# A change to a kernel

A Trainium2 kernel in raw Bass. Each change is traced through the code before it is run; then its result is given, and at the end why.

## The inputs

From the reference program:

~~~python
kernel_name = 'mk_prb_d4_jaxref_r8_532a94'
~~~

The reference program's inputs, by name, type and shape:

~~~text
L0_attn_x: float32 [4, 1024, 128]
L0_attn_W_qkv: float32 [128, 384]
L0_attn_b_qkv: float32 [384]
L0_attn_W_out: float32 [128, 128]
L0_attn_b_out: float32 [128]
L0_ffn_wqkv: float32 [2, 128, 1536]
L0_ffn_q_scale: float32 [2, 64]
L0_ffn_k_scale: float32 [2, 64]
L0_ffn_wo: float32 [2, 512, 128]
L0_ffn_ln_g: float32 [2, 128]
L0_ffn_ln_b: float32 [2, 128]
L0_ffn_w1: float32 [2, 128, 682]
L0_ffn_b1: float32 [2, 682]
L0_ffn_w2: float32 [2, 341, 128]
L0_ffn_b2: float32 [2, 128]
L1_attn_Wq: float32 [128, 128]
L1_attn_Wk: float32 [128, 128]
L1_attn_Wv: float32 [128, 128]
L1_attn_Wo: float32 [128, 128]
L1_ffn_gate_w: float32 [8, 128]
L1_ffn_w1: float32 [8, 128, 256]
L1_ffn_w2: float32 [8, 256, 128]
L1_ffn_w3: float32 [8, 128, 256]
L2_attn_w_qkv: float32 [384, 128]
L2_attn_w_gated: float32 [128, 128]
L2_attn_w_proj: float32 [128, 128]
L2_attn_gn_weight: float32 [128]
L2_attn_gn_bias: float32 [128]
L2_ffn_router_w: float32 [8, 128]
L2_ffn_gate_w: float32 [8, 128, 256]
L2_ffn_gate_b: float32 [8, 256]
L2_ffn_up_w: float32 [8, 128, 256]
L2_ffn_up_b: float32 [8, 256]
L2_ffn_down_w: float32 [8, 256, 128]
L2_ffn_down_b: float32 [8, 128]
L3_attn_Wq: float32 [128, 128]
L3_attn_bq: float32 [128]
L3_attn_Wdown: float32 [128, 32]
L3_attn_bdown: float32 [32]
L3_attn_Wup: float32 [32, 256]
L3_attn_bup: float32 [256]
L3_attn_Wout: float32 [128, 128]
L3_attn_bout: float32 [128]
L3_ffn_Wg: float32 [128, 8]
L3_ffn_We: float32 [128, 128]
L3_ffn_be: float32 [128]
~~~

## The kernel

This version passes the check below. Parts that the changes do not touch are left out, as marked.

~~~python
from contextlib import ExitStack
import numpy as np
import concourse.bass as bass
from concourse import mybir
ALU = mybir.AluOpType
ACT = mybir.ActivationFunctionType
AX = mybir.AxisListType
F32 = mybir.dt.float32
BF16 = mybir.dt.bfloat16
ds = bass.ds
P = 128
D = 128
BATCH, SEQ = 4, 1024
TOK = BATCH * SEQ
CH = 512
NCH = TOK // CH
TPB = SEQ // P
EPS = 1e-5
HEADS, HD = 16, 8
# ... lines 20 to 24 left out
class Scope:
# ... lines 26 to 33 left out
    def sb(self, name, shape, dt=F32):
        return self.ctx.enter_context(self.nc.sbuf_tensor(f"{self.name}_{name}", shape, dt))
    def ps(self, name, shape, dt=F32):
        return self.ctx.enter_context(self.nc.psum_tensor(f"{self.name}_{name}", shape, dt))
    def sem(self, name):
        self.sems.append(self.nc.alloc_semaphore(f"{self.name}_{name}"))
# ... lines 40 to 58 left out
def layernorm(nc, name, src, dst, tables, gain=None, shift=None):
    centre, average, eps_col, ident = tables
    CB = CH // P
    with ExitStack() as ctx:
# ... lines 63 to 72 left out
        with nc.Block() as block:
# ... lines 74 to 125 left out
            def _(dve):
# ... lines 127 to 129 left out
                def invert(n):
                    dve.wait_ge(rooted, n + 1)
                    nc.vector.reciprocal(rstd[:, n], std[:, n]).then_inc(inverted, 1)
# ... lines 133 to 148 left out
def narrow_attention(nc, name, w, c, xn, res, norm, routed, hall, wall):
# ... lines 150 to 163 left out
    for i in range(UNITS * NS):
        exp_base.append(exp_base[-1] + exps_of(i % NS))
        masked_base.append(masked_base[-1] + is_diagonal(i % NS))
    maxima = ([("row", g, qb) for g in range(2) for qb in range(4, TPB)] + [("two", g, 0) for g in range(2)]
              + [("three", g, qb) for g in range(2) for qb in (3, 7)] + [("one", 0, 0)]
# ... lines 169 to 175 stand in the diff
            plan[max(-1, u * NS - LEAD + n * 12 // NM)].append(("max", u, n))
        plan[max(-1, u * NS - 4)].append(("turn", u, 0))
        plan[u * NS + 7].append(("norm", u, 0))
        plan[u * NS + NS + 3].append(("norm", u, 1))
        if u % QUADS == QUADS - 1:
            plan[u * NS + NS + 5].append(("context", b, 0))
            plan[u * NS + NS + 6].append(("out", b, 0))
        if u % QUADS == 0 and b + 1 < BATCH:
# ... lines 184 to 205 stand in the diff
            read_before.append((who, counts[who]))
    def reads(job):
        return read_before[number[job]][1]
    with ExitStack() as ctx:
        s = Scope(nc, ctx, name)
        wqk, wv, wo = s.sb("wqk", [P, 2, D]), s.sb("wv", [P, D]), s.sb("wo", [P, D])
        ident, identb = s.sb("ident", [P, P]), s.sb("identb", [P, P], BF16)
# ... lines 213 to 219 left out
        rest = hall[:, TPB * HEADS * 32 + 2 * SEQ:].rearrange("p (a n) -> p a n", a=2)
# ... lines 221 to 230 left out
        inv = s.sb("inv", [P, 2, 4, 4])
# ... lines 232 to 247 left out
        with nc.Block() as block:
            @block.tensor
            def _(pe):
                def free_slot(job):
                    n = number[job]
                    if n >= 2:
                        who, count = read_before[n - 2]
# ... lines 255 to 291 left out
                def values(b):
                    sl = free_slot(("values", b, 0))
                    for kb in range(TPB):
                        mm = nc.tensor.matmul(ab[:, sl, kb // 4, kb % 4 * P:kb % 4 * P + P],
                                              xn[:, b * SEQ + kb * P:b * SEQ + kb * P + P], wv[:], start=True,
                                              stop=True, skip_group_check=True)
                    mm.then_inc(ab_full, 1)
# ... lines 299 to 322 left out
                def one_job(job, half):
# ... lines 324 to 329 left out
                    elif kind == "values":
                        values(a)
                    elif kind == "turn":
                        turn_maxima(a)
                    elif kind == "norm":
# ... lines 335 to 340 stand in the diff
                        routed.pe_count(a, ab[:, free_slot(job), 0], pe).then_inc(ab_full, 1)
                    elif kind == "turnx":
                        routed.pe_turn(a, ab[:, free_slot(job), 0]).then_inc(ab_full, 1)
# ... lines 344 to 346 left out
                def scores(i, u, t, e):
                    ch, kb = STEPS[t]
                    at = first_column(t)
# ... lines 350 to 360 left out
                def weigh(i):
                    u, t = divmod(i, NS)
                    ch, kb = STEPS[t]
                    at = first_column(t)
                    pe.wait_ge(exp_done, exp_base[i + 1])
                    if is_diagonal(t):
                        pe.wait_ge(masked, masked_base[i + 1])
                    if kb == 0 and 2 * u + ch:
                        pe.wait_ge(o_copied, 2 * u + ch)
                    for h in range(4):
                        mm = nc.tensor.matmul(ob[32 * h:32 * h + 32, at:CH],
                                              vq[u // QUADS % 2][:, kb, 4 * (u % QUADS) + h], pr[:, i % PRS, h, at:CH],
                                              start=kb == 0, stop=kb == 4 * ch + 3, skip_group_check=True)
                    mm.then_inc(pv_done, 1)
# ... lines 375 to 379 left out
                for i, u, t in steps():
                    if t == 0:
                        pe.wait_ge(m_landed, 32 * (u + 1))
                        if u % QUADS == 0:
                            pe.wait_ge(ab_read["act"], reads(("values", u // QUADS, 0)))
# ... lines 385 to 406 left out
            def _(act):
                def evacuate(job):
# ... lines 409 to 414 left out
                    elif kind == "proj":
# ... lines 416 to 419 left out
                        nc.scalar.activation(raw[:, i], got, ACT.Copy).then_inc(ab_read["act"], 1)
                    elif kind == "values":
# ... lines 422 to 424 left out
                        nc.scalar.activation(vq[b % 2][:, :, :, 0:HD], got.rearrange("p (t h d) -> p t h d", h=HEADS, d=HD),
                                             ACT.Copy).then_inc(ab_read["act"], 1)
                    else:
                        if b:
                            act.wait_ge(ab_full, number["out", b - 1, 0] + 1)
                        nc.scalar.activation(ctxf[:], got, ACT.Copy).then_inc(ab_read["act"], 1)
                def copy_sums(u, ch):
# ... lines 432 to 434 left out
                    nc.scalar.activation(osum[:, ch], ob[:], ACT.Copy).then_inc(o_copied, 1)
                evacuate(("proj", 0, 1))
                act.wait_ge(ab_read["act"], 1)
                nc.scalar.activation(part[:, 1, 0], raw[:, 1], ACT.Copy).then_inc(high0, 1)
                evacuate(("proj", 0, 0))
                act.wait_ge(ab_read["act"], 2)
                nc.scalar.activation(part[:, 0, 0], raw[:, 0], ACT.Copy).then_inc(high0, 1)
                act.wait_ge(rest0, 1)
                nc.scalar.activation(part[:, 1, 1, 0:CH], rest[:, 0], ACT.Copy).then_inc(mid0, 1)
                act.wait_ge(rest0, 2)
                nc.scalar.activation(part[:, 1, 1, CH:], rest[:, 1], ACT.Copy).then_inc(mid0, 1)
                act.wait_ge(rest0, 3)
                nc.scalar.activation(part[:, 0, 1, 0:CH], rest[:, 0], ACT.Copy).then_inc(mid0, 1)
# ... lines 448 to 453 stand in the diff
                        act.wait_ge(pv_done, i - PRS + 1)
                    for e in range(exps_of(t)):
# ... lines 456 to 460 left out
                        else:
                            nc.scalar.activation(
                                pr[:, i % PRS].rearrange("p (g j) n -> p g j n", j=2)[:, :, e, at:CH],
                                st[:, n % STB, 0:2 * (CH - at)].rearrange("p (g n) -> p g n", g=2), ACT.Exp,
                                scale=SCALE8).then_inc(exp_done, 1)
# ... lines 466 to 473 stand in the diff
                        copy_sums(u - 1, 1)
                copy_sums(UNITS - 1, 1)
                for i in range(UNITS * NS, UNITS * NS + 8):
                    for job in plan[i]:
# ... lines 478 to 480 left out
            def _(pool):
# ... lines 482 to 486 left out
                def split_maxima(u):
# ... lines 488 to 493 left out
                    nc.gpsimd.tensor_tensor(negrest[:], neg[:, sl], negpart[:, sl, :, 0],
                                            ALU.subtract).then_inc(neg_step, 1)
# ... lines 496 to 498 left out
                    nc.gpsimd.tensor_tensor(negpart[:, sl, :, 2], negrest[:], negpart[:, sl, :, 1],
                                            ALU.subtract).then_inc(neg_step, 1)
                def split(b, k):
# ... lines 502 to 504 left out
                    if k % 8 == 0:
                        pool.wait_ge(ab_read["act"], reads(("proj", b, i)))
# ... lines 507 to 511 left out
                    elif op == 1:
                        nc.gpsimd.tensor_tensor(rest[:, half], raw[:, i, cols], part[:, i, 0, cols],
                                                ALU.subtract).then_inc(split_step, 1)
                    elif op == 2:
                        nc.gpsimd.tensor_copy(part[:, i, 1, cols], rest[:, half]).then_inc(split_step, 1)
# ... lines 517 to 520 left out
                for i, u, t in steps():
                    at = first_column(t)
# ... lines 523 to 537 left out
            def _(dve):
# ... lines 539 to 553 left out
                def maximum(u, n):
                    kind, g, qb = maxima[n]
                    sl = number["max", u, n] % 2
                    top = tops[:, u % 2].rearrange("p (j g) n -> p j g n", g=2)
# ... lines 558 to 561 left out
                    elif kind == "three":
                        lo = qb * 8 + (0 if qb == 3 else 4)
# ... lines 564 to 595 left out
                def normalise(u, ch):
# ... lines 597 to 600 left out
                    nc.vector.reciprocal(inv[:, ch], got[:, :, :, HD]).then_inc(inverted, 1)
# ... lines 602 to 604 left out
                    nc.vector.tensor_tensor(ctxt[:, b % 2, 4 * ch:4 * ch + 4, 4 * q:4 * q + 4], got[:, :, :, 0:HD],
                                            inv[:, ch].rearrange("p t (h a) -> p t h a", a=1)
                                            .broadcast_to([P, 4, 4, HD]), ALU.mult).then_inc(ctx_ready, 1)
# ... lines 608 to 615 left out
                for i in sorted(plan):
                    for kind, a, n in plan[i]:
# ... lines 618 to 627 left out
                        elif kind in ("logits", "count"):
                            dve.wait_ge(ab_full, number[kind, a, n] + 1)
                            got = ab[:, number[kind, a, n] % 2, 0]
                            if kind == "logits":
                                routed.dve_tops(a, got, dve)
# ... lines 633 to 648 stand in the diff
                    for sl, l in enumerate(K_PART if i else Q_PART):
                        sp.dma_start(stacked[i, :, sl, :, b * SEQ:b * SEQ + SEQ], part[:, i, l]).then_inc(wrote, 16)
                def load(u):
# ... lines 652 to 689 left out
def headwise_attention(nc, name, w, c, xn, res, norm, latent=False):
    NB = TOK // P
    with ExitStack() as ctx:
# ... lines 693 to 698 left out
        ident = s.sb("ident", [P, P])
# ... lines 700 to 714 left out
        top = s.sb("top", [P, HEADS])
        less = s.sb("less", [P, 2, HEADS, HEADS])
        total, inv = s.sb("total", [P, HEADS]), s.sb("inv", [P, HEADS])
# ... lines 718 to 723 left out
        score, prob = sp_ps[:, 0], sp_ps[:, 1]
# ... lines 725 to 727 left out
        less_ready, ex_ready, summed, inverted = (s.sem("less_ready"), s.sem("ex_ready"), s.sem("summed"),
# ... lines 729 to 868 left out
                def weigh(i):
                    dve.wait_ge(ex_ready, i + 1)
                    nc.vector.tensor_reduce(total[:], ex_of(i), AX.X, ALU.add).then_inc(summed, 1)
                    dve.wait_ge(summed, i + 1)
                    nc.vector.reciprocal(inv[:], total[:]).then_inc(inverted, 1)
                    dve.wait_ge(inverted, i + 1)
                    if i >= 1:
                        dve.wait_ge(pv_ready, i)
                    nc.vector.tensor_tensor(prob, ex_of(i), over(inv), ALU.mult).then_inc(prob_ready, 1)
                    dve.wait_ge(prob_ready, i + 1)
                    if i >= 2:
                        dve.wait_ge(ct_full, i - 1)
                    pgh = prob.rearrange("p h (g a) -> p g h a", a=1).broadcast_to([P, HEADS, HEADS, HD])
                    vgd = (qkv[:, i % 4, 2 * D:3 * D].rearrange("p (g a d) -> p g a d", a=1, d=HD)
                           .broadcast_to([P, HEADS, HEADS, HD]))
                    nc.vector.tensor_tensor(pv[:, i % 2], pgh, vgd, ALU.mult).then_inc(pv_ready, 1)
# ... lines 885 to 906 left out
EXPERTS, HID = 8, 256
NBLK = TOK // P
def route(nc, name, gate, tables, xn, kind, rows, rows_f=None):
    CAP = TOK // EXPERTS
    wide = 1 if kind == "switch" else EXPERTS
    with ExitStack() as ctx:
# ... lines 913 to 916 left out
        prob, less, a, b2, hot1, hot2 = (field("prob"), field("less"), field("a"), field("b2"), field("hot1"),
                                         field("hot2"))
        hotb = field("hotb", BF16)
        top, inv = s.sb("top", [P, NBLK]), s.sb("inv", [P, NBLK])
        wt = s.sb("wt", [P, NBLK, wide])
        rest = s.sb("rest", [P, NBLK, wide])
# ... lines 923 to 926 left out
        logits, less_ready, exped, step = s.sem("logits"), s.sem("less_ready"), s.sem("exped"), s.sem("step")
# ... lines 928 to 932 left out
        with nc.Block() as block:
# ... lines 934 to 968 left out
            def _(dve):
# ... lines 970 to 1010 left out
                nc.vector.tensor_tensor(parts[:, :, 2], rest[:], parts[:, :, 1], ALU.subtract).then_inc(parted, 1)
GROUPS = [(0, 24), (24, 32)]
# ... lines 1013 to 1016 left out
WALL = 2 * HID + 2 * D + 4
class Routing:
    def __init__(self, nc, s, c, xn, gate, tables, ident, slots_x, biased):
        self.nc, self.xn, self.gate, self.ident, self.slots_x, self.biased = nc, xn, gate, ident, slots_x, biased
        self.rev, self.identb, self.tri, self.onesb = tables
        nt = max(hi - lo for lo, hi in GROUPS)
# ... lines 1023 to 1032 stand in the diff
        self.slot_base = s.sb("slot_base", [P, EXPERTS])
        self.slots_f, self.owner_f = s.sb("slots_f", [P, nt, 2]), s.sb("owner_f", [1, max(TILES)])
        self.slots = s.sb("slots", [P, NBLK, 2], mybir.dt.uint32)
        self.past = s.sb("past", [1, max(TILES), EXPERTS])
        self.owner = s.sb("owner", [1, TT], mybir.dt.int32)
        self.xt = s.sb("xt", [P, XTR, 4, P])
        self.less_ready, self.exped, self.step = s.sem("less_ready"), s.sem("exped"), s.sem("step")
# ... lines 1040 to 1044 left out
    def pe_logits(self, g, out):
        lo, hi = GROUPS[g]
        for i in range(lo, hi):
            at = (i - lo) * EXPERTS
# ... lines 1049 to 1051 left out
    def pe_count(self, g, out, pe):
        lo, hi = GROUPS[g]
# ... lines 1054 to 1057 left out
        for i in range(lo, hi):
            mm = self.nc.tensor.matmul(cnt[:, i - lo + 1:hi - lo + 1], self.onesb[:],
                                       self.hotb[:, i:i + 1].broadcast_to([P, hi - i, EXPERTS]), start=False,
                                       stop=i == hi - 1, skip_group_check=True)
        return mm
    def pe_turn(self, n, out):
        for j in range(4):
            mm = self.nc.tensor.transpose(out[:, j * P:j * P + P], self.xn[:, (4 * n + j) * P:(4 * n + j + 1) * P],
# ... lines 1066 to 1074 stand in the diff
        self.nc.scalar.activation(self.xt[:, n % XTR], got.rearrange("p (j n) -> p j n", n=P), ACT.Copy).then_inc(
            released, 1)
        act.wait_ge(released, count)
# ... lines 1078 to 1088 left out
    def dve_chained(self, instruction, dve):
        self.steps_done += 1
        instruction.then_inc(self.step, 1)
        dve.wait_ge(self.step, self.steps_done)
# ... lines 1093 to 1116 stand in the diff
        self.dve_chained(v.tensor_tensor(prob, a, self.dve_over(inv, nb), ALU.mult), dve)
        self.dve_first_max(g, prob, self.gates[:, b, 0], self.hot[:, b, 0], dve)
# ... lines 1119 to 1125 stand in the diff
        v.tensor_tensor(self.hotb[:, b], self.hot[:, b, 0], self.hot[:, b, 1], ALU.add).then_inc(self.hot_ready, 1)
        if self.biased:
            self.dve_chained(v.tensor_tensor(top, self.gates[:, b, 0], self.gates[:, b, 1], ALU.add), dve)
            self.dve_chained(v.tensor_scalar(top, top, 1e-9, None, ALU.add), dve)
            self.dve_chained(v.reciprocal(inv, top), dve)
            self.dve_chained(v.tensor_tensor(self.gates[:, b], self.gates[:, b],
# ... lines 1132 to 1139 stand in the diff
        lo, hi = GROUPS[g]
# ... lines 1141 to 1157 stand in the diff
    def dve_owner(self, g, dve):
        v, T = self.nc.vector, TILES[g]
        dve.wait_ge(self.slots_ready, g + 1)
        self.dve_chained(v.tensor_tensor(self.end[0:1], self.base[0:1], self.count[0:1], ALU.add), dve)
        self.dve_chained(v.tensor_tensor(self.past[:, 0:T, 0:EXPERTS - 1],
                                         self.iota[:, 0:T].broadcast_to([1, T, EXPERTS - 1]),
                                         self.end[0:1, 0:EXPERTS - 1].rearrange("p (a e) -> p a e", a=1)
                                         .broadcast_to([1, T, EXPERTS - 1]), ALU.is_ge), dve)
        self.dve_chained(v.tensor_reduce(self.owner_f[:, 0:T], self.past[:, 0:T, 0:EXPERTS - 1], AX.X, ALU.add), dve)
        v.tensor_copy(self.owner[:, FIRST[g]:FIRST[g + 1]], self.owner_f[:, 0:T]).then_inc(self.owner_ready, 1)
        dve.wait_ge(self.owner_ready, g + 1)
def experts(nc, name, w, res, routed, hall, slots_x, slots_y, biased):
# ... lines 1170 to 1181 left out
    with ExitStack() as ctx:
        s = Scope(nc, ctx, name)
        b2 = s.sb("b2", [P, EXPERTS * D]) if biased else None
        wall, ident = hall[:, 0:EXPERTS * WALL], routed.ident
        gates, slots, owner = routed.gates, routed.slots, routed.owner
# ... lines 1187 to 1203 left out
        with nc.Block() as block:
# ... lines 1205 to 1316 left out
            def _(dve):
# ... lines 1318 to 1350 left out
                def weigh(n):
                    dve.wait_ge(gathered[n], 128)
                    if n >= 1:
                        dve.wait_ge(comb_full, n)
                    for j in range(8):
                        i, k = 4 * n + j // 2, j % 2
                        ins = nc.vector.tensor_scalar(gated[:, j], yg[:, i, k], gates[:, i, k:k + 1], None, ALU.mult)
                    ins.then_inc(gated_done, 1)
# ... lines 1359 to 1443 left out
def retention(nc, name, w, c, xn, res, norm, routed, hall, wall):
    STEPS = 8
    JPB = 4 * STEPS
    PADDED = D + HD
    plan = {}
    for S in range(-STEPS, (BATCH + 1) * STEPS):
        b, i = divmod(S, STEPS)
        jobs = []
        if 0 <= b + 1 < BATCH:
            jobs += {0: [("qk", b + 1, 0), ("qk", b + 1, 1)], 1: [("qk", b + 1, 2), ("qk", b + 1, 3)],
                     2: [("qk", b + 1, 4), ("qk", b + 1, 5)], 3: [("qk", b + 1, 6), ("qk", b + 1, 7)],
                     4: [("v", b + 1, 0), ("v", b + 1, 1)], 5: [("kt", b + 1, 0), ("kt", b + 1, 1)],
                     6: [("kv", b + 1, 0), ("kv", b + 1, 1)]}.get(i, [])
        if 0 <= b - 1 < BATCH:
            jobs += {2: [("mean", b - 1, 0)], 4: [("var", b - 1, 0)], 5: [("gate", b - 1, 0)], 6: [("gate", b - 1, 1)],
                     7: [("out", b - 1, 0), ("out", b - 1, 1)]}.get(i, [])
# ... lines 1460 to 1470 stand in the diff
    for S in sorted(plan):
        for job in plan[S]:
# ... lines 1473 to 1478 left out
    with ExitStack() as ctx:
# ... lines 1480 to 1490 left out
        ident = s.sb("ident", [P, P])
# ... lines 1492 to 1519 left out
        with nc.Block() as block:
            @block.tensor
            def _(pe):
                def free_slot(job):
                    n = number[job]
                    if n >= 2:
                        who, count = read_by[n - 2]
                        pe.wait_ge(ab_read[who], count)
                    return n % 2
                def one_job(job):
# ... lines 1530 to 1537 left out
                    elif kind == "v":
                        for j in range(4):
                            at = b * SEQ + (4 * k + j) * P
# ... lines 1541 to 1590 left out
                def within(G):
# ... lines 1592 to 1597 left out
                    for j in range(4):
                        for i in range(4):
                            at = jj * D + 32 * i
# ... lines 1601 to 1612 left out
            def _(act):
                def evacuate(job):
# ... lines 1615 to 1619 left out
                    elif kind == "v":
# ... lines 1621 to 1626 left out
                        for jj in range(4):
                            at = jj * PADDED
# ... lines 1629 to 1698 left out
            def _(pool):
                nc.gpsimd.memset(state[:], 0.0).then_inc(preset, 1)
                nc.gpsimd.memset(v4[:, 0], 0.0).then_inc(preset, 1)
                for b in range(BATCH):
# ... lines 1703 to 1711 left out
                    nc.gpsimd.tensor_tensor(kdec[:], kr[:].rearrange("p (t n) -> p t n", n=P),
                                            dk[:].broadcast_to([P, TPB, P]), ALU.mult).then_inc(kdec_ready, 1)
                    pool.wait_ge(roped, b + 1)
                    if b:
                        pool.wait_ge(from_done, 2 * b)
                    nc.gpsimd.tensor_tensor(qdec[:], qr[:, b % 2].rearrange("p (t n) -> p t n", n=P),
                                            dq[:].broadcast_to([P, TPB, P]), ALU.mult).then_inc(qdec_ready, 1)
                    for n in {1: (0,), 2: (1, 2), 3: (3, 4, 5, 6, 7)}.get(b, ()):
                        for x in range(4):
                            routed.pool_scatter(4 * n + x, 0, pool)
                            routed.pool_scatter(4 * n + x, 1, pool)
            @block.sync
            def _(sp):
# ... lines 1725 to 1728 left out
            def _(dve):
                def evacuate(job):
# ... lines 1731 to 1748 left out
                    elif kind == "kv":
# ... lines 1750 to 1752 left out
                        nc.vector.tensor_tensor(kv[:, 4 * k:4 * k + m], ab[:, n % 2, 0:m],
                                                blockmask[:].broadcast_to([P, m, P]), ALU.mult).then_inc(ab_read["dve"], 1)
# ... lines 1755 to 1790 left out
                def invert(b):
                    dve.wait_ge(rooted, b + 1)
                    nc.vector.reciprocal(stat[:, 7:8], stat[:, 6:7]).then_inc(stat_step, 1)
                    dve.wait_ge(stat_step, b * STATS + 4)
                    nc.vector.tensor_tensor(stat[:, 8:9], stat[:, 7:8], gn[:, 0:1], ALU.mult).then_inc(stat_step, 1)
# ... lines 1796 to 1800 left out
                for S, b, i in steps():
# ... lines 1802 to 1808 left out
                    if S in route_at:
                        stage, g = route_at[S]
# ... lines 1811 to 1827 left out
def constants_retention(c):
    f = np.float32
    half = np.arange(0, HD, 2, dtype=f)
    inv = (1.0 / f(10000.0) ** (half / f(HD))).astype(f)
# ... lines 1832 to 1858 left out
WH, WD, WINDOW, DEPTH = 8, 64, 64, 2
INNER = WH * WD
# ... lines 1861 to 1878 left out
def window_attention(nc, name, w, c, ht, src, dst, meanwhile, blank=None):
    NB = TOK // P
    PAIRS = INNER // P
    with ExitStack() as ctx:
# ... lines 1883 to 1887 left out
        ident, identb = s.sb("ident", [P, P]), s.sb("identb", [P, P], BF16)
# ... lines 1889 to 1902 left out
        ex = s.sb("ex", [P, 2, 2, PAIRS, P])
        pt = s.sb("pt", [P, 2, 2, PAIRS, P])
        sums, inv = s.sb("sums", [P, 2, 2, PAIRS]), s.sb("inv", [P, 2, 2, PAIRS])
        ot = s.sb("ot", [P, 2, PAIRS, P])
        qk_ps, t_ps = s.ps("qk_ps", [P, 2, CH]), s.ps("t_ps", [P, 2, CH])
# ... lines 1908 to 1914 left out
        rotated, k_ready, t_full, qkt_copied, kprev_ready = (
            s.sem("rotated"), s.sem("k_ready"), s.sem("t_full"), s.sem("qkt_copied"), s.sem("kprev_ready"))
        v_full, v_copied, vmix_ready = s.sem("v_full"), s.sem("v_copied"), s.sem("vmix_ready")
        s_full, topped, shift_ready, ex_ready = s.sem("s_full"), s.sem("topped"), s.sem("shift_ready"), s.sem("ex_ready")
        pt_full, pt_copied, inverted, weighted = (
            s.sem("pt_full"), s.sem("pt_copied"), s.sem("inverted"), s.sem("weighted"))
# ... lines 1921 to 1933 left out
        def exists(i):
            return 0 <= i < NB
        with nc.Block() as block:
# ... lines 1937 to 1945 left out
            def _(pe):
# ... lines 1947 to 1957 left out
                def turn_qk(i):
                    sl = i % 2
                    if i >= 2:
                        pe.wait_ge(pt_copied, 2 * i - 2)
# ... lines 1962 to 1968 left out
                def scores(i):
# ... lines 1970 to 1977 left out
                    pe.wait_ge(qkt_copied, 2 * i + 2)
                    pe.wait_ge(kprev_ready, i + 1)
                    for j in range(PAIRS):
                        for win in range(2):
                            for par in range(2):
                                d = slice(WD * par, WD * par + WD)
                                keys = (kt[d, sl, j, 0:P] if win == 0 else
                                        kt[d, sl, j].rearrange("p (a n) -> p a n", n=WINDOW)[:, 0:3:2])
                                mm = nc.tensor.matmul(sv_ps[rows(win), sl, par, j * P:j * P + P],
# ... lines 1987 to 2001 stand in the diff
                    pe.wait_ge(pt_copied, 2 * i + 2)
                    for j in range(PAIRS):
                        for win, of in ((0, vmix[:, sl]), (1, v[:, i % 3])):
                            for par in range(2):
                                mm = nc.tensor.matmul(
                                    sv_ps[WD * par:WD * par + WD, sl, 0, j * P + WINDOW * win:j * P + WINDOW * win + WINDOW],
                                    of[:, 2 * j + par], pt[:, sl, par, j, rows(win)], start=True, stop=True,
                                    skip_group_check=True)
                    mm.then_inc(ot_full, 1)
                def output(i):
                    sl = i % 2
                    pe.wait_ge(ot_copied, i + 1)
                    for j in range(PAIRS):
                        mm = nc.tensor.matmul(sv_ps[:, sl, 1, 0:P], wo[:, j], ot[:, sl, j], start=j == 0,
                                              stop=j == PAIRS - 1)
                    mm.then_inc(out_full, 1)
                for i in range(-3, NB):
# ... lines 2019 to 2034 stand in the diff
                    sl = i % 2
                    act.wait_ge(t_full, i + 1)
# ... lines 2037 to 2039 left out
                    nc.scalar.activation(qt[:, sl].rearrange("p j n -> p (j n)"), t_ps[:, 0],
                                         ACT.Copy).then_inc(qkt_copied, 1)
                    nc.scalar.activation(kt[:, sl].rearrange("p j (a n) -> p j a n", n=WINDOW)[:, :, 0:3:2],
                                         t_ps[:, 1].rearrange("p (j a n) -> p j a n", j=PAIRS, a=2),
                                         ACT.Copy).then_inc(qkt_copied, 1)
# ... lines 2045 to 2051 left out
                def exponentials(i, par):
                    sl = i % 2
                    if i >= 2:
                        act.wait_ge(pt_full, 2 * i - 2)
                    act.wait_ge(shift_ready, 2 * i + par + 1)
                    for j in range(PAIRS):
                        h = 2 * j + par
                        e = nc.scalar.activation(ex[:, sl, par, j], sv_ps[:, sl, par, j * P:j * P + P], ACT.Exp,
# ... lines 2060 to 2073 stand in the diff
                    if i >= 2:
                        act.wait_ge(out_full, i - 1)
                    nc.scalar.activation(ot[:, sl].rearrange("p j n -> p (j n)"), sv_ps[:, sl, 0],
                                         ACT.Copy).then_inc(ot_copied, 1)
                def copy_v(i):
                    act.wait_ge(v_full, i + 1)
                    if i >= 3:
                        act.wait_ge(ot_full, i - 2)
                        act.wait_ge(vmix_ready, 2 * i - 2)
                    nc.scalar.activation(v[:, i % 3, :, 0:WD], sv_ps[:, i % 2, 0].rearrange("p (h d) -> p h d", h=WH),
                                         ACT.Copy).then_inc(v_copied, 1)
# ... lines 2085 to 2101 stand in the diff
                    pool.wait_ge(qkt_copied, 2 * max(i, 1))
                    if i >= 2:
                        pool.wait_ge(s_full, i - 1)
# ... lines 2105 to 2107 left out
                def mix_values(i):
# ... lines 2109 to 2112 left out
                    nc.gpsimd.tensor_copy(vmix[0:WINDOW, i % 2, :, 0:WD], v[0:WINDOW, i % 3, :, 0:WD]
                                          ).then_inc(vmix_ready, 1)
                    pool.wait_ge(vmix_ready, 2 * i + 1)
                    nc.gpsimd.tensor_copy(vmix[WINDOW:P, i % 2, :, 0:WD], v[WINDOW:P, max(i - 1, 0) % 3, :, 0:WD]
                                          ).then_inc(vmix_ready, 1)
                def inverse_norm(i):
                    pool.wait_ge(norm_ready, i + 1)
                    if i >= 1:
                        pool.wait_ge(vmix_ready, 2 * i)
                    if i >= 2:
                        pool.wait_ge(ex_ready, 2 * i - 2)
                    nc.gpsimd.tensor_tensor(rnorm[:, i % 2], clipped[:, i % 2], minus_half[:],
                                            ALU.pow).then_inc(rnorm_ready, 1)
# ... lines 2126 to 2143 stand in the diff
            def _(dve):
                def factor(i, f, lo, hi):
                    t4 = table[:, i % TPB:i % TPB + 1, f:f + 2, lo:hi].rearrange("p t f (a d) -> p (t f) a d", a=1)
                    return t4.broadcast_to([P, 2, WH, hi - lo])
# ... lines 2148 to 2155 left out
                def rotate_straight(i):
                    sl = i % 2
                    proj = qk_ps[:].rearrange("p a (h d) -> p a h d", d=WD)
# ... lines 2159 to 2161 left out
                def rotate_across(i):
                    sl, half = i % 2, WD // 2
                    proj = qk_ps[:].rearrange("p a (h d) -> p a h d", d=WD)
# ... lines 2165 to 2169 left out
                def unit_keys(i):
# ... lines 2171 to 2177 left out
                    nc.vector.tensor_tensor(kn[:, sl].rearrange("p (h d) -> p h d", d=WD),
                                            rot[:, sl, 1].rearrange("p (h d) -> p h d", d=WD),
                                            rnorm[:, sl, WH:2 * WH].rearrange("p (h a) -> p h a", a=1)
                                            .broadcast_to([P, WH, WD]), ALU.mult).then_inc(k_ready, 1)
                def tops(i):
# ... lines 2183 to 2186 left out
                    for par in range(2):
                        nc.vector.tensor_reduce(ntop[:, sl, par], sv_ps[:, sl, par].rearrange("p (j n) -> p j n", n=P),
                                                AX.X, ALU.max, negate=True).then_inc(topped, 1)
                        dve.wait_ge(topped, 2 * i + par + 1)
# ... lines 2191 to 2193 left out
                def invert(i, par):
                    sl = i % 2
                    dve.wait_ge(ex_ready, 2 * i + par + 1)
                    if i >= 2:
                        dve.wait_ge(weighted, 2 * i - 3 + par)
                    nc.vector.reciprocal(inv[:, sl, par], sums[:, sl, par]).then_inc(inverted, 1)
# ... lines 2200 to 2203 left out
                for i in range(-3, NB):
                    if exists(i + 1):
                        tops(i + 1)
                    if exists(i + 2):
                        unit_keys(i + 2)
                    if exists(i + 1):
                        invert(i + 1, 0)
# ... lines 2211 to 2222 stand in the diff
    with ExitStack() as ctx:
        s = Scope(nc, ctx, name)
        w1, w2 = s.sb("w1", [P, 2 * FF]), s.sb("w2", [P, J, D])
# ... lines 2226 to 2235 left out
        with nc.Block() as block:
            @block.tensor
            def _(pe):
                with nc.tensor.Fori(0, NCH // 2) as n:
                    def down(k):
                        i, j, sl, lo, m = jobs[k]
# ... lines 2242 to 2299 left out
def constants_local(c):
    f = np.float32
    half = np.arange(0, WD, 2, dtype=f)
    inv = (1.0 / f(10000.0) ** (half / f(WD))).astype(f)
# ... lines 2304 to 2316 left out
    q, second, j = row % WINDOW, row >= WINDOW, key % WINDOW
# ... lines 2318 to 2338 left out
def build_program(nc, t, out):
    with ExitStack() as ctx:
# ... lines 2341 to 2344 left out
        eps_col, ident = s.sb("eps_col", [P, 1]), s.sb("ident", [P, P])
# ... lines 2346 to 2349 left out
        gates = s.sb("gates", [P, 3, EXPERTS])
# ... lines 2351 to 2401 left out
    inv = (1.0 / f(10000.0) ** (np.arange(0, HD, 2, dtype=f) / f(HD))).astype(f)
# ... lines 2403 to 2436 left out
def kernel(**inputs):
# ... lines 2438 to 2441 left out
    for key, a in {**constants(), **layout({k: np.asarray(v) for k, v in inputs.items()})}.items():
        a = np.ascontiguousarray(a)
        arrays[f"in_{key}"] = a
        views[key] = nc.dram_tensor(f"in_{key}", a.shape, mybir.dt.from_np(a.dtype), kind="ExternalInput").ap()
# ... lines 2446 to 2449 left out
~~~

## The check

Each version is built for the chip and then run in the instruction-level simulator with its race detector on. The run must end, and the outputs must be finite and agree with the reference within bounds. A version can fail by a data race, a semaphore race, a deadlock, NaN or inf, wrong values, a read of memory that it has not written, or a refusal by the build. The simulator fills memory that was never written with NaN and refuses most reads of bytes that still belong to an earlier tile.

## Change 1, to the kernel above

~~~diff
--- before.py
+++ after.py
@@ -169,7 +169,9 @@
               + [("diag", g, lo) for g in range(2) for lo in (0, 4)])
     NM = len(maxima)
     plan = {i: [] for i in range(-1, UNITS * NS + 8)}
-    plan[-1] += [("proj", 0, 1), ("proj", 0, 0), ("values", 0, 0)]
+    plan[-1] += [("proj", 0, 1), ("proj", 0, 0), ("values", 0, 0), ("logits", 0, 0), ("logits", 1, 0), ("first", 0, 0),
+                 ("first", 1, 0), ("second", 0, 0), ("count", 0, 0), ("second", 1, 0), ("count", 1, 0), ("place", 0, 0),
+                 ("owner", 0, 0), ("place", 1, 0), ("owner", 1, 0)]
     for u in range(UNITS):
         b = u // QUADS
         for n in range(NM):
@@ -184,22 +186,20 @@
             plan[u * NS + 1].append(("proj", b + 1, 1))
             plan[u * NS + 3].append(("proj", b + 1, 0))
             plan[u * NS + 5].append(("values", b + 1, 0))
-    route_at, scatter_at = {}, {}
-    for g in range(len(GROUPS)):
-        plan[3 + 17 * g].append(("logits", g, 0))
-        plan[14 + 17 * g].append(("count", g, 0))
-        for at, stage in ((5, "exponential"), (8, "first"), (11, "second"), (16, "place"), (18, "owner")):
-            route_at[at + 17 * g] = (stage, g)
+    scatter_at = {}
     for n in range(NCH):
         u = n // 2 * QUADS + 2 + n % 2
         plan[u * NS + 1].append(("turnx", n, 0))
         for x in range(4):
             scatter_at[u * NS + 4 + x] = 4 * n + x
     BY_ACT = ("proj", "values", "context", "turnx")
+    ON_DVE = ("first", "second", "place", "owner")
     number, read_before = {}, []
     counts = {"act": 0, "dve": 0}
     for i in sorted(plan):
         for job in plan[i]:
+            if job[0] in ON_DVE:
+                continue
             number[job] = len(number)
             who = "act" if job[0] in BY_ACT else "dve"
             counts[who] += 1
@@ -335,6 +335,8 @@
                         turn_sums(a, n)
                     elif kind == "context":
                         turn_context(a)
+                    elif kind in ON_DVE:
+                        pass
                     elif kind == "logits":
                         routed.pe_logits(a, ab[:, free_slot(job), 0]).then_inc(ab_full, 1)
                     elif kind == "count":
@@ -448,6 +450,8 @@
                 act.wait_ge(rest0, 4)
                 nc.scalar.activation(part[:, 0, 1, CH:], rest[:, 1], ACT.Copy).then_inc(mid0, 1)
                 evacuate(("values", 0, 0))
+                for g in range(len(GROUPS)):
+                    routed.act_exponential(g, act)
                 for i, u, t in steps():
                     at = first_column(t)
                     if i >= PRS:
@@ -466,8 +470,6 @@
                     for job in plan[i]:
                         if job[0] in BY_ACT:
                             evacuate(job)
-                    if i in route_at and route_at[i][0] == "exponential":
-                        routed.act_exponential(route_at[i][1], act)
                     if t == 3 + LAG:
                         copy_sums(u, 0)
                     if t == LAG - 1 and u:
@@ -633,16 +635,14 @@
                             else:
                                 routed.dve_ranks(a, got, dve)
                             dve.sem_inc(ab_read["dve"], 1)
-                    if i in route_at:
-                        stage, g = route_at[i]
-                        if stage == "first":
-                            routed.dve_first(g, dve)
-                        elif stage == "second":
-                            routed.dve_second(g, dve)
-                        elif stage == "place":
-                            routed.dve_place(g, dve)
-                        elif stage == "owner":
-                            routed.dve_owner(g, dve)
+                        elif kind == "first":
+                            routed.dve_first(a, dve)
+                        elif kind == "second":
+                            routed.dve_second(a, dve)
+                        elif kind == "place":
+                            routed.dve_place(a, dve)
+                        elif kind == "owner":
+                            routed.dve_owner(a, dve)
             @block.sync
             def _(sp):
                 def write(b, i):
@@ -1023,10 +1023,10 @@
         self.thr, self.low = s.sb("thr", [P, 1, nt]), s.sb("low", [P, EXPERTS, EXPERTS])
         self.iota = s.sb("iota", [1, max(TILES), 1])
         self.loads = [(self.thr[:], c["moe_thr"][:, :, 0:nt]), (self.low[:], c["moe_low"]), (self.iota[:], c["moe_iota"])]
-        self.a, self.less, self.prob, self.m = (s.sb(n, [P, nt, EXPERTS]) for n in ("a", "less", "prob", "m"))
+        self.a, self.less, self.prob, self.m = (s.sb(n, [P, NBLK, EXPERTS]) for n in ("a", "less", "prob", "m"))
         self.hot, self.hotb = s.sb("hot", [P, NBLK, 2, EXPERTS]), s.sb("hotb", [P, NBLK, EXPERTS], BF16)
-        self.top, self.inv, self.gates = s.sb("top", [P, nt]), s.sb("inv", [P, nt]), s.sb("gates", [P, NBLK, 2])
-        self.ranks = s.sb("ranks", [P, nt + 1, EXPERTS])
+        self.top, self.inv, self.gates = s.sb("top", [P, NBLK]), s.sb("inv", [P, NBLK]), s.sb("gates", [P, NBLK, 2])
+        self.ranks = s.sb("ranks", [P, NBLK + len(GROUPS), EXPERTS])
         self.over_thr, self.count = s.sb("over_thr", [P, EXPERTS, nt]), s.sb("count", [P, EXPERTS])
         self.below, self.base, self.end = (s.sb("below", [P, EXPERTS, EXPERTS]), s.sb("base", [P, EXPERTS]),
                                            s.sb("end", [P, EXPERTS]))
@@ -1066,9 +1066,9 @@
                                           self.ident[:])
         return mm
     def act_exponential(self, g, act):
-        nb = GROUPS[g][1] - GROUPS[g][0]
+        b = slice(*GROUPS[g])
         act.wait_ge(self.less_ready, g + 1)
-        self.nc.scalar.activation(self.a[:, 0:nb], self.less[:, 0:nb], ACT.Exp).then_inc(self.exped, 1)
+        self.nc.scalar.activation(self.a[:, b], self.less[:, b], ACT.Exp).then_inc(self.exped, 1)
     def act_copy(self, n, got, act, released, count):
         if n >= XTR:
             act.wait_ge(self.unit_sent[n - XTR], 128)
@@ -1093,24 +1093,24 @@
     def dve_over(self, t, nb):
         return t.rearrange("p (n a) -> p n a", a=1).broadcast_to([P, nb, EXPERTS])
     def dve_first_max(self, g, src, value, out, dve):
-        nb = GROUPS[g][1] - GROUPS[g][0]
-        m, top, v = self.m[:, 0:nb], self.top[:, 0:nb], self.nc.vector
+        nb, b = GROUPS[g][1] - GROUPS[g][0], slice(*GROUPS[g])
+        m, top, v = self.m[:, b], self.top[:, b], self.nc.vector
         self.dve_chained(v.tensor_reduce(value, src, AX.X, ALU.max), dve)
         self.dve_chained(v.tensor_tensor(m, src, self.dve_over(value, nb), ALU.is_equal), dve)
         self.dve_chained(v.tensor_tensor(m, m, self.rev[:].broadcast_to([P, nb, EXPERTS]), ALU.mult), dve)
         self.dve_chained(v.tensor_reduce(top, m, AX.X, ALU.max), dve)
         self.dve_chained(v.tensor_tensor(out, m, self.dve_over(top, nb), ALU.is_equal), dve)
     def dve_tops(self, g, got, dve):
-        nb = GROUPS[g][1] - GROUPS[g][0]
+        nb, b = GROUPS[g][1] - GROUPS[g][0], slice(*GROUPS[g])
         logit = got[:, 0:nb * EXPERTS].rearrange("p (n e) -> p n e", e=EXPERTS)
-        top, v = self.top[:, 0:nb], self.nc.vector
+        top, v = self.top[:, b], self.nc.vector
         self.dve_chained(v.tensor_reduce(top, logit, AX.X, ALU.max), dve)
-        v.tensor_tensor(self.less[:, 0:nb], logit, self.dve_over(top, nb), ALU.subtract).then_inc(self.less_ready, 1)
+        v.tensor_tensor(self.less[:, b], logit, self.dve_over(top, nb), ALU.subtract).then_inc(self.less_ready, 1)
         dve.wait_ge(self.less_ready, g + 1)
     def dve_first(self, g, dve):
         lo, hi = GROUPS[g]
         nb, b = hi - lo, slice(lo, hi)
-        a, prob, top, inv, v = self.a[:, 0:nb], self.prob[:, 0:nb], self.top[:, 0:nb], self.inv[:, 0:nb], self.nc.vector
+        a, prob, top, inv, v = self.a[:, b], self.prob[:, b], self.top[:, b], self.inv[:, b], self.nc.vector
         dve.wait_ge(self.exped, g + 1)
         self.dve_chained(v.tensor_reduce(top, a, AX.X, ALU.add), dve)
         self.dve_chained(v.reciprocal(inv, top), dve)
@@ -1119,7 +1119,7 @@
     def dve_second(self, g, dve):
         lo, hi = GROUPS[g]
         nb, b = hi - lo, slice(lo, hi)
-        rest, prob, top, inv, v = self.a[:, 0:nb], self.prob[:, 0:nb], self.top[:, 0:nb], self.inv[:, 0:nb], self.nc.vector
+        rest, prob, top, inv, v = self.a[:, b], self.prob[:, b], self.top[:, b], self.inv[:, b], self.nc.vector
         self.dve_chained(v.scalar_tensor_tensor(out=rest, in0=self.hot[:, b, 0], scalar=-2.0, in1=prob, op0=ALU.mult,
                                                 op1=ALU.add), dve)
         self.dve_first_max(g, rest, self.gates[:, b, 1], self.hot[:, b, 1], dve)
@@ -1132,8 +1132,9 @@
                                              inv.rearrange("p (n a) -> p n a", a=1).broadcast_to([P, nb, 2]),
                                              ALU.mult), dve)
     def dve_ranks(self, g, got, dve):
-        nb = GROUPS[g][1] - GROUPS[g][0]
-        self.nc.vector.tensor_copy(self.ranks[:, 0:nb + 1].rearrange("p n e -> p (n e)"),
+        lo, hi = GROUPS[g]
+        nb = hi - lo
+        self.nc.vector.tensor_copy(self.ranks[:, lo + g:hi + g + 1].rearrange("p n e -> p (n e)"),
                                    got[:, 0:(nb + 1) * EXPERTS]).then_inc(self.ranked, 1)
         dve.wait_ge(self.ranked, g + 1)
     def dve_place(self, g, dve):
@@ -1141,17 +1142,17 @@
         nb, b, v = hi - lo, slice(lo, hi), self.nc.vector
         over_thr = self.over_thr[:, :, 0:nb]
         self.dve_chained(v.tensor_tensor(
-            over_thr, self.ranks[:, nb].rearrange("p (e a) -> p e a", a=1).broadcast_to([P, EXPERTS, nb]),
+            over_thr, self.ranks[:, hi + g].rearrange("p (e a) -> p e a", a=1).broadcast_to([P, EXPERTS, nb]),
             self.thr[:, :, 0:nb].broadcast_to([P, EXPERTS, nb]), ALU.is_gt), dve)
         self.dve_chained(v.tensor_reduce(self.count[:], over_thr, AX.X, ALU.add), dve)
         self.dve_chained(v.tensor_tensor(self.below[:], self.count[:].rearrange("p (a e) -> p a e", a=1)
                                          .broadcast_to([P, EXPERTS, EXPERTS]), self.low[:], ALU.mult), dve)
         self.dve_chained(v.tensor_reduce(self.base[:], self.below[:], AX.X, ALU.add), dve)
         self.dve_chained(v.tensor_scalar(self.slot_base[:], self.base[:], float(P), -1.0, ALU.mult, ALU.add), dve)
-        self.dve_chained(v.tensor_tensor(self.ranks[:, 0:nb], self.ranks[:, 0:nb],
+        self.dve_chained(v.tensor_tensor(self.ranks[:, lo + g:hi + g], self.ranks[:, lo + g:hi + g],
                                          self.slot_base[:].rearrange("p (a e) -> p a e", a=1)
                                          .broadcast_to([P, nb, EXPERTS]), ALU.add), dve)
-        self.dve_chained(v.tensor_tensor(self.hot[:, b], self.hot[:, b], self.ranks[:, 0:nb].rearrange(
+        self.dve_chained(v.tensor_tensor(self.hot[:, b], self.hot[:, b], self.ranks[:, lo + g:hi + g].rearrange(
             "p n (a e) -> p n a e", a=1).broadcast_to([P, nb, 2, EXPERTS]), ALU.mult), dve)
         self.dve_chained(v.tensor_reduce(self.slots_f[:, 0:nb], self.hot[:, b], AX.X, ALU.add), dve)
         v.tensor_copy(self.slots[:, b], self.slots_f[:, 0:nb]).then_inc(self.slots_ready, 1)
@@ -1460,11 +1461,12 @@
         plan[S] = jobs
     route_at = {}
     for g in range(len(GROUPS)):
-        plan[-7 + 7 * g].append(("logits", g, 0))
-        plan[-3 + 7 * g].append(("count", g, 0))
-        for at, stage in ((-6, "exponential"), (-5, "first"), (-4, "second"), (-2, "place"), (-1, "owner")):
-            route_at[at + 7 * g] = (stage, g)
-    for n, S in enumerate((6, 9, 13, 18, 21, 23, 25, 27)):
+        plan[-4].append(("logits", g, 0))
+        plan[4 + g].append(("count", g, 0))
+        for at, stage in ((-3 + g, "exponential"), (g, "first"), (2 + g, "second"), (5 + 3 * g, "place"),
+                          (6 + 3 * g, "owner")):
+            route_at[at] = (stage, g)
+    for n, S in enumerate((4, 6, 8, 14, 16, 18, 22, 24)):
         plan[S].append(("turnx", n, 0))
     number, read_by = {}, []
     counts = {"act": 0, "dve": 0}
@@ -1987,15 +1989,14 @@
                                                       qt[d, sl, j, rows(win)], keys, start=False, stop=True,
                                                       skip_group_check=True)
                     mm.then_inc(s_full, 1)
-                def turn_p(i):
+                def turn_p(i, par):
                     sl = i % 2
-                    for par in range(2):
-                        if i + 1 < NB:
-                            pe.wait_ge(qkt_copied, 2 * i + 3 + par)
-                        pe.wait_ge(weighted, 2 * i + par + 1)
-                        for j in range(PAIRS):
-                            mm = nc.tensor.transpose(t_ps[:, par, j * P:j * P + P], ex[:, sl, par, j], ident[:])
-                        mm.then_inc(pt_full, 1)
+                    if i + 1 < NB:
+                        pe.wait_ge(qkt_copied, 2 * i + 3 + par)
+                    pe.wait_ge(weighted, 2 * i + par + 1)
+                    for j in range(PAIRS):
+                        mm = nc.tensor.transpose(t_ps[:, par, j * P:j * P + P], ex[:, sl, par, j], ident[:])
+                    mm.then_inc(pt_full, 1)
                 def values(i):
                     sl = i % 2
                     pe.wait_ge(vmix_ready, 2 * i + 2)
@@ -2019,16 +2020,18 @@
                     if exists(i + 1):
                         scores(i + 1)
                     if exists(i):
-                        values(i)
+                        turn_p(i, 1)
                     if exists(i + 3):
                         project_qk(i + 3)
+                    if exists(i):
+                        values(i)
                     if exists(i + 2):
                         turn_qk(i + 2)
                         project_v(i + 2)
                     if exists(i):
                         output(i)
                     if exists(i + 1):
-                        turn_p(i + 1)
+                        turn_p(i + 1, 0)
             @block.scalar
             def _(act):
                 def copy_qkt(i):
@@ -2060,14 +2063,13 @@
                                                  scale=rnorm[:, sl, h:h + 1], bias=shift[:, sl, par, j:j + 1],
                                                  accum_out=sums[:, sl, par, j:j + 1])
                     e.then_inc(ex_ready, 1)
-                def copy_pt(i):
+                def copy_pt(i, par):
                     sl = i % 2
                     if i >= 2:
                         act.wait_ge(ot_full, i - 1)
-                    for par in range(2):
-                        act.wait_ge(pt_full, 2 * i + par + 1)
-                        nc.scalar.activation(pt[:, sl, par].rearrange("p j n -> p (j n)"), t_ps[:, par],
-                                             ACT.Copy).then_inc(pt_copied, 1)
+                    act.wait_ge(pt_full, 2 * i + par + 1)
+                    nc.scalar.activation(pt[:, sl, par].rearrange("p j n -> p (j n)"), t_ps[:, par],
+                                         ACT.Copy).then_inc(pt_copied, 1)
                 def copy_ot(i):
                     sl = i % 2
                     act.wait_ge(ot_full, i + 1)
@@ -2085,17 +2087,18 @@
                 for i in range(-3, NB):
                     if exists(i + 1):
                         exponentials(i + 1, 0)
+                    if exists(i):
+                        copy_pt(i, 1)
                     if exists(i + 3):
                         square(i + 3)
                     if exists(i):
                         copy_ot(i)
-                    if exists(i + 1):
-                        exponentials(i + 1, 1)
                     if exists(i + 2):
                         copy_qkt(i + 2)
                         copy_v(i + 2)
                     if exists(i + 1):
-                        copy_pt(i + 1)
+                        exponentials(i + 1, 1)
+                        copy_pt(i + 1, 0)
             @block.gpsimd
             def _(pool):
                 def previous_keys(i):
@@ -2126,18 +2129,18 @@
                 def weigh(i, par):
                     sl = i % 2
                     pool.wait_ge(inverted, 2 * i + par + 1)
-                    pool.wait_ge(vmix_ready, 2 * i + 2)
+                    pool.wait_ge(vmix_ready, min(2 * i + 2 + 2 * par, 2 * NB))
                     nc.gpsimd.tensor_tensor(ex[:, sl, par], ex[:, sl, par],
                                             inv[:, sl, par].rearrange("p (j a) -> p j a", a=1)
                                             .broadcast_to([P, PAIRS, P]), ALU.mult).then_inc(weighted, 1)
                 for i in range(-3, NB):
                     if exists(i + 1):
                         weigh(i + 1, 0)
-                        weigh(i + 1, 1)
                     if exists(i + 2):
                         previous_keys(i + 2)
-                    if exists(i + 2):
                         mix_values(i + 2)
+                    if exists(i + 1):
+                        weigh(i + 1, 1)
                     if exists(i + 3):
                         inverse_norm(i + 3)
             @block.vector
@@ -2211,12 +2214,12 @@
                     if exists(i + 3):
                         rotate_straight(i + 3)
                         rotate_across(i + 3)
-                    if exists(i + 1):
-                        invert(i + 1, 1)
                     if exists(i):
                         store(i)
                     if exists(i + 3):
                         norms(i + 3)
+                    if exists(i + 1):
+                        invert(i + 1, 1)
 def geglu(nc, name, w, hn, xf, meanwhile, total=None):
     parts = [(j * P, min(P, FF - j * P)) for j in range((FF + P - 1) // P)]
     J = len(parts)
~~~

### Trace

1. Hunks in order.
 - Narrow plan: both groups' routing moves into `plan[-1]`. `ON_DVE` jobs are skipped in `number`. The `ab` slots and `ab_full`/`ab_read` counts shift.
 - PE `one_job` passes over `ON_DVE` kinds.
 - ACT runs both `act_exponential` calls before its loop and drops the in-loop one.
 - DVE turns the stages into plan kinds.
 - `Routing`: `a, less, prob, m, top, inv` get NBLK columns, and `ranks` gets NBLK+2.
 - The `Routing` helpers are re-indexed.
 - Retention: new steps for routing and `turnx`.
 - Window attention: `turn_p` and `copy_pt` are split by `par`. The order changes on PE, ACT, Pool and DVE. The `weigh` wait becomes `min(2*i+2+2*par, 2*NB)`.

2. Narrow numbers. proj 0 and 1, values 2, logits 3 and 4, count 5 and 6; the max jobs appended to `plan[-1]` follow. `free_slot(logits 0)` waits on read_before[1] = act 2, and logits 1 waits for act 3 (values). Count 0 waits for dve 1 and count 1 for dve 2. DVE posts `ab_read["dve"]` after `dve_tops`, which has waited on `less_ready`. So the slots are released after their reads.

3. Can the narrow prologue lock? DVE order: logits 0, logits 1, first 0, first 1, second 0, count 0, second 1, count 1, place 0, owner 0, place 1, owner 1. first 0 waits `exped` 1. ACT gives it after values and `less_ready` 1. ACT's second exponential needs `less_ready` 2, so logits 1, so `ab_read["act"]` 3, which ACT posted just before. Count 0 needs second 0, which lies ahead of it on DVE. None of these needs a scores matmul. The lines that run `plan[-1]` on PE (375-379) and the head of `one_job` are left out. The printed chain is acyclic.

4. Indices. Group 0 (0,24): ranks 0:25, total row 24. Group 1 (24,32): `lo+g` = 25, `hi+g+1` = 34, total row 33. The buffer has 24+8+2 = 34 rows. Copy width: 25*8 = 200 and 9*8 = 72, matching `got[:, 0:(nb+1)*EXPERTS]`. `hot`, `hotb` and `gates` already had NBLK. `count`, `base` and `end` stay shared, but owner 0 runs before place 1 in the narrow order. place 0 multiplies only `hot[:, 0:24]`, and count 1 reads `hotb`. Growth: 4*8*8*4 = 1024 B, plus 64 B for top and inv, plus 9*32 = 288 B, or 1376 B per partition. No total can be formed.

5. Retention routing. logits at -4 (both groups); exponential -3, -2; first 0, 1; second 2, 3; count 4, 5; place 5, 8; owner 6, 9. The ten `route_at` keys are distinct, so no stage is overwritten. Group 1's tops, exponential and first do not destroy group 0's `less`, `a` or `prob`, because the columns are disjoint. Count 0 at 4 follows second 0 at 2, and count 1 at 5 follows second 1 at 3. owner 0 at 6 precedes place 1 at 8, so `base` and `count` survive.

6. Retention `turnx` at 4, 6, 8, 14, 16, 18, 22, 24. `act_copy` waits `unit_sent[n - XTR]` for 128. Pool sends unit 0 in b=1, units 1 and 2 in b=2, and 3 to 7 in b=3, each after `from_done` 2b. Can ACT stop at n=6 (S=22) for a unit that Pool cannot send yet? With XTR 4 it needs unit 2, sent after `from_done` 4, which concerns batches 0 and 1 (S up to 15). With XTR 3 it needs unit 3, after `from_done` 6, which concerns batch 2 (S 16 to 23). XTR and the steps of those matmuls are left out. This remains a risk, but no printed line makes a cycle. Slots: place 0 at 5 and place 1 at 8 come before Pool's units in b=2 and b=3; unit 0 simply waits for 5.

7. Window, middle trip i.
 PE: scores(i+1), turn_p(i,1), project_qk(i+3), values(i), turn_qk(i+2), project_v(i+2), output(i), turn_p(i+1,0).
 ACT: exp(i+1,0), copy_pt(i,1), square(i+3), copy_ot(i), copy_qkt(i+2), copy_v(i+2), exp(i+1,1), copy_pt(i+1,0).
 Pool: weigh(i+1,0), keys(i+2), mix(i+2), weigh(i+1,1), inverse_norm(i+3).
 DVE: tops, unit_keys, invert 0, rotates, store, norms, invert 1.
 turn_p(i,1) needs `weighted` 2i+2 from the previous trip. values(i) needs `pt_copied` 2i+2, from copy_pt(i,1), which needs turn_p(i,1). turn_p(i+1,0) needs `qkt_copied` 2i+5, the first copy of i+2, and `weighted` 2i+3. weigh(i+1,1) waits `vmix_ready` 2i+6, which mix(i+2) just before it posts. mix needs copy_v(i+2), which comes before exp(i+1,1) on ACT. No cycle.

8. Ends. i=-1: weigh(0,0) waits `vmix_ready` 2, from mix(0); weigh(0,1) waits 4, from mix(1); inverse_norm(2) waits `ex_ready` 2, satisfied by exp(0,1). i=NB-2: weigh(NB-1,1) waits min(2NB+2, 2NB) = 2NB, reached. i=NB-1: turn_p(NB-1,1), copy_pt, values and output complete the counts.

9. PSUM reuse. `t_ps` has one 2 KiB bank per par. turn_qk(i+2) overwrites both after `pt_copied` 2i+2, both copies of i. turn_p(i+1,0) writes bank 0 while ACT may read bank 1; the Trainium skill's PSUM page says different banks do not collide. turn_p(i,1) has `qkt_copied` 2i+4. At NB-1 the `qkt_copied` wait falls away, but values(NB-2) waited for both earlier copies.

10. project_qk(i+3) now precedes values(i), losing that wait's cover for `qk_ps`. Does anything replace it? turn_p(i,1) ahead of it waits `weighted` 2i+2, hence invert(i,1), which follows rotates(i+2) on DVE, and exp(i,1), which follows square(i+2) on ACT. Cover holds.

11. SBUF reuse. exp(j) waits `pt_full` 2j-2, both turns of j-2, before rewriting `ex` and `sums`. copy_pt(i,par) waits `ot_full` i-1. inverse_norm(i+3) rewrites rnorm's slot of i+1 after `ex_ready` 2i+4, which includes the moved exp(i+1,1). Each semaphore counted per `par` keeps one producer and alternating order.

12. Forecast: the riskiest printed access is project_qk over `qk_ps`, closed by `pe.wait_ge(weighted, 2 * i + par + 1)` in turn_p(i,1). The unseen part is the `xt` ring in retention with `turnx` at 22, a possible hang, not established. The change should pass.

Verdict before the run: it passes the check (chance of passing: 75 in 100).

### Result

The version passed the check. It also gave the right result on a Trainium2 chip.

## Why change 1 passed

A near version read memory that it had not written, or went out of bounds:

~~~text
RuntimeError: Attempt to read data for sbuf tensor f2r_hot (id: 179) accessed memory that's potentially conflicting with
  - f1r_a (line 35, 
~~~

From that version to this one:

~~~diff
--- before.py
+++ after.py
@@ -1462,9 +1462,10 @@
     route_at = {}
     for g in range(len(GROUPS)):
-        plan[-8].append(("logits", g, 0))
-        plan[g].append(("count", g, 0))
-        for at, stage in ((-6, "exponential"), (-5, "first"), (-3, "second"), (1, "place"), (3, "owner")):
-            route_at[at + g] = (stage, g)
-    for n, S in enumerate((1, 3, 10, 12, 18, 20, 22, 24)):
+        plan[-4].append(("logits", g, 0))
+        plan[4 + g].append(("count", g, 0))
+        for at, stage in ((-3 + g, "exponential"), (g, "first"), (2 + g, "second"), (5 + 3 * g, "place"),
+                          (6 + 3 * g, "owner")):
+            route_at[at] = (stage, g)
+    for n, S in enumerate((4, 6, 8, 14, 16, 18, 22, 24)):
         plan[S].append(("turnx", n, 0))
     number, read_by = {}, []
@@ -1718,5 +1719,5 @@
                     nc.gpsimd.tensor_tensor(qdec[:], qr[:, b % 2].rearrange("p (t n) -> p t n", n=P),
                                             dq[:].broadcast_to([P, TPB, P]), ALU.mult).then_inc(qdec_ready, 1)
-                    for n in {1: (0, 1), 2: (2, 3), 3: (4, 5, 6, 7)}.get(b, ()):
+                    for n in {1: (0,), 2: (1, 2), 3: (3, 4, 5, 6, 7)}.get(b, ()):
                         for x in range(4):
                             routed.pool_scatter(4 * n + x, 0, pool)
~~~

The easiest place to break is the retention `route_at` table, which holds one stage per step; a repeated key silently replaces an earlier stage.

In the near version the stages were stored with `route_at[at + g]` over -6, -5, -3, 1, 3. Group 0 stored "first" at -5, then group 1 stored "exponential" at -6 + 1 = -5. So `dve_first(0)` was dropped, and `hot[:, 0:24, 0]` was never written. `dve_second` reads `self.hot[:, b, 0]` as `in0`. The message names `f2r_hot` conflicting with `f1r_a`, an earlier tile whose bytes `hot` now holds. It does not name the instruction, so that read in `dve_second(0)` is the likely one.

Here `(-3 + g, "exponential"), (g, "first"), (2 + g, "second"), (5 + 3 * g, "place"), (6 + 3 * g, "owner")` gives -3, -2, 0, 1, 2, 3, 5, 8, 6, 9: ten keys for ten stages, with each first before its second. The deciding rule, that a dict key keeps only its last value, comes from the code; the refusal comes from the message.

The passing kernel before the change used `at + 7 * g` with stages from -6 to -1, so its keys -6 to -1 except -3, and 1 to 6 except 4, never met. The near version on a chip: not run.

The trace in hindsight. The forecast was right. Step 5 decided it: "The ten `route_at` keys are distinct, so no stage is overwritten" is exactly what the near version lacked. Step 12 instead named `qk_ps` as the riskiest access, which step 10 had closed. 

Step 6 rested on left-out lines, XTR and the place of the matmuls behind `from_done`, and left a possible hang open; the pass shows that this schedule ends. Step 4 left the space total unformed, and the build accepted it. Step 3 leaned on the unprinted head of `one_job`; that run also ended.

To carry over. When stages of several groups are packed into one dictionary keyed by step that holds one stage per step, list every key for every group and check that none repeats, since an overwritten stage leaves its output buffer unwritten.
